# A change to a kernel

A Trainium2 kernel in raw Bass. Each change is traced through the code before it is run; then its result is given, and at the end why.

## The inputs

From the reference program:

~~~python
kernel_name = 'mk_prb_d1_jaxref_r8_4bef2e'
_drawn_inputs = setup_inputs
def setup_inputs(seed: int=0):
    np.random.seed(seed)
    _w = jnp.asarray
    def _L0_attn_setup():
        import jax, jax.numpy as jnp
        import numpy as np
        N_HEAD = 16
        HEAD_SIZE = 128
        EMBED = 128
        MULTI_HEAD_SIZE = HEAD_SIZE // N_HEAD
        B, S = (4, 256)
        key = jax.random.key(seed)
        k1, k2, k3, k4 = jax.random.split(key, 4)
        x = jax.random.normal(k1, (B, S, EMBED), dtype=jnp.float32)
        w_qkv = jax.random.normal(k2, (3 * HEAD_SIZE, EMBED), dtype=jnp.float32) * 0.02
        w_proj = jax.random.normal(k3, (EMBED, HEAD_SIZE), dtype=jnp.float32) * 0.02
        b_proj = jax.random.normal(k4, (EMBED,), dtype=jnp.float32) * 0.02
        return {'x': x, 'w_qkv': w_qkv, 'w_proj': w_proj, 'b_proj': b_proj}
    _L0_attn_in = _L0_attn_setup()
    def _L0_ffn_setup():
        import jax, jax.numpy as jnp
        import numpy as np
        D_IN, D_H, D_OUT = (128, 128, 128)
        D_MOE = 512
        N_EXPERTS = 8
        TOP_K = 2
        key = jax.random.key(seed)
        ks = jax.random.split(key, 10)
        s = lambda d: 1.0 / np.sqrt(d)
        x = jax.random.normal(ks[0], (2, 256, D_IN), dtype=jnp.float32)
        W_in = jax.random.normal(ks[1], (D_IN, D_H), dtype=jnp.float32) * s(D_IN)
        b_in = jnp.zeros((D_H,), jnp.float32)
        W_gate = jax.random.normal(ks[2], (D_H, N_EXPERTS), dtype=jnp.float32) * s(D_H)
        b_gate = jnp.zeros((N_EXPERTS,), jnp.float32)
        W1 = jax.random.normal(ks[3], (N_EXPERTS, D_H, D_MOE), dtype=jnp.float32) * s(D_H)
        b1 = jnp.zeros((N_EXPERTS, D_MOE), jnp.float32)
        W2 = jax.random.normal(ks[4], (N_EXPERTS, D_MOE, D_H), dtype=jnp.float32) * s(D_MOE)
        b2 = jnp.zeros((N_EXPERTS, D_H), jnp.float32)
        W_out = jax.random.normal(ks[5], (D_H, D_OUT), dtype=jnp.float32) * s(D_H)
        b_out = jnp.zeros((D_OUT,), jnp.float32)
        return {'x': x, 'W_in': W_in, 'b_in': b_in, 'W_gate': W_gate, 'b_gate': b_gate, 'W1': W1, 'b1': b1, 'W2': W2, 'b2': b2, 'W_out': W_out, 'b_out': b_out}
    _L0_ffn_in = _L0_ffn_setup()
    _d = {'L0_attn_x': _L0_attn_in['x'], 'L0_attn_w_qkv': _L0_attn_in['w_qkv'], 'L0_attn_w_proj': _L0_attn_in['w_proj'], 'L0_attn_b_proj': _L0_attn_in['b_proj'], 'L0_ffn_W_in': _L0_ffn_in['W_in'], 'L0_ffn_b_in': _L0_ffn_in['b_in'], 'L0_ffn_W_gate': _L0_ffn_in['W_gate'], 'L0_ffn_b_gate': _L0_ffn_in['b_gate'], 'L0_ffn_W1': _L0_ffn_in['W1'], 'L0_ffn_b1': _L0_ffn_in['b1'], 'L0_ffn_W2': _L0_ffn_in['W2'], 'L0_ffn_b2': _L0_ffn_in['b2'], 'L0_ffn_W_out': _L0_ffn_in['W_out'], 'L0_ffn_b_out': _L0_ffn_in['b_out']}
    _x0 = _d['L0_attn_x']
    _d['L0_attn_x'] = jax.random.normal(jax.random.fold_in(jax.random.key(seed), 1), (1, 2048, 128), dtype=_x0.dtype)
    del _x0
    return _d
def setup_inputs(seed=0):
    import zlib
    import numpy as np
    out = dict(_drawn_inputs(seed))
    spreads = {'L0_ffn_b_in': (0.0, 0.1),
     'L0_ffn_b_gate': (0.0, 0.1),
     'L0_ffn_b1': (0.0, 0.492),
     'L0_ffn_b2': (0.0, 0.356),
     'L0_ffn_b_out': (0.0, 0.1)}
    factors = {'L0_attn_w_qkv': 8.0, 'L0_attn_w_proj': 8.0, 'L0_attn_b_proj': 8.994}
    for name, (base, spread) in spreads.items():
        noise = np.random.default_rng([zlib.crc32(name.encode()), seed]).standard_normal(out[name].shape)
        drawn = base * np.exp(spread * noise) if base else spread * noise
        out[name] = jnp.asarray(drawn.astype(out[name].dtype))
    for name, factor in factors.items():
        out[name] = (out[name] * factor).astype(out[name].dtype)
    return out
~~~

## The kernel

This version passes the check below. Parts that the changes do not touch are left out, as marked.

~~~python
import concourse.bass as bass
from concourse import mybir
from contextlib import ExitStack
FP32 = mybir.dt.float32
FP32R = mybir.dt.float32r
I32 = mybir.dt.int32
ALU = mybir.AluOpType
ACT = mybir.ActivationFunctionType
AX = mybir.AxisListType
def attention_moe_kernel(nc, x, w_qkv, w_proj, b_proj, w_in, b_in, w_gate, b_gate,
                         w1, b1, w2, b2, w_out, b_out, out):
    P = 128
    S, D = x.shape[1], x.shape[2]
    NT = S // P
    NE, _, DM = w1.shape
    HC = DM // P
    BK = 512
    NR = S // BK
    TB = BK // P
    TOPK = 2
    SL = P
    MT = (TOPK * S + NE * (SL - 1)) // SL
    MS = MT + 1
    ER = 2 * DM + D + HC
    HW = D + NE
    HEADS = 16
    SCALE = 1.0 / float(D // HEADS) ** 0.5
    EPS = 1e-5
    LOWEST = -3.0e38
    GROUPS = [(0, 256), (256, 256), (512, 512), (1024, 512), (1536, 256), (1792, 256)]
    PRE = 3
    WHOLE = 0
    PAIR_STEP = [[4, 5, 5, 6], [1, 2, 2, 3, 3, 4, 4, 5], [1, 2, 4, 5, 7, 8, 10, 11], [1, 4, 7, 10], [1, 2, 3, 4], []]
    NG = len(GROUPS)
    SIZE = [n for _, n in GROUPS]
    CH = [BK // n for n in SIZE]
    STEPS = [NT // c for c in CH]
    FIRST = [sum(STEPS[:g]) for g in range(NG + 1)]
    TILES = [n // P for n in SIZE]
    PAIRS = [2 * t for t in TILES]
    FIRST_PAIR = [sum(PAIRS[:g]) for g in range(NG + 1)]
    ROUNDS = [t // 2 for t in TILES]
    FIRST_ROUND = [sum(ROUNDS[:g]) for g in range(NG + 1)]
    BASE_B = FIRST[PRE]
    LAST = FIRST[NG]
    PLAIN = FIRST[WHOLE]
    BY_DVE = [2, 2, 3, 3]
    NORMED = [sum(BY_DVE[:r + 1]) for r in range(NR)]
    def group_of(i):
        return max(g for g in range(NG) if FIRST[g] <= i)
    def pairs_at(g, k):
        return [m for m, at in enumerate(PAIR_STEP[g]) if at == k]
    def weighed_at(s):
        return [j for j in range(NT) if 5 + (13 * (j + 1)) // 8 == s]
    BLOCK_AT = {12: 0, 21: 1, 25: 2}
    ctx = ExitStack()
    with ctx:
        def sb(name, shape, dt=FP32):
            return ctx.enter_context(nc.sbuf_tensor(name, shape, dt))
        def sem(name):
            return ctx.enter_context(nc.semaphore(name))
        def raw(ap):
            return ap.bitcast(FP32)
        slots_in = nc.dram_tensor("slots_in", (MT * SL, D), FP32, kind="Internal").ap()
        slots_out = nc.dram_tensor("slots_out", (MT * SL, D), FP32, kind="Internal").ap()
        x_sb = sb("x_sb", [P, NT, D])
        xn = sb("xn", [P, NT, D])
        xn_hi = sb("xn_hi", [P, NT, D], FP32R)
        xn_lo = sb("xn_lo", [P, NT, D], FP32R)
        xnT_hi = sb("xnT_hi", [P, S], FP32R)
        xnT_lo = sb("xnT_lo", [P, S], FP32R)
        hl = sb("hl", [P, NT, HW])
        q_hi = sb("q_hi", [P, 2, BK], FP32R)
        q_lo = sb("q_lo", [P, 2, BK], FP32R)
        pf = sb("pf", [P, 3, BK])
        ph = sb("ph", [P, 3, BK], FP32R)
        pl = sb("pl", [P, 3, BK], FP32R)
        ut = sb("ut", [P, BK])
        o_sb = sb("o_sb", [P, 2, 2, D])
        wtab = sb("wtab", [P, NE, ER])
        wst = sb("wst", [P, 4, ER])
        mid = sb("mid", [P, 2, HC, SL])
        xg = sb("xg", [P, 8, D])
        xgT = sb("xgT", [P, 2, SL])
        y_sb = sb("y_sb", [P, 4, D])
        cT = sb("cT", [P, BK])
        ident = sb("ident", [P, HW])
        less0 = sb("less0", [P, P])
        tri = sb("tri", [P, P])
        ones = sb("ones", [P, P])
        w_raw = sb("w_raw", [P, 4, D])
        wdiff = sb("wdiff", [P, 3, D])
        w_in_raw = sb("w_in_raw", [P, D])
        b1_raw = sb("b1_raw", [NE * HC, P])
        winT = sb("winT", [P, D])
        mm_hi = sb("mm_hi", [P, D], FP32R)
        mm_lo = sb("mm_lo", [P, D], FP32R)
        hw_hi = sb("hw_hi", [P, HW], FP32R)
        hw_lo = sb("hw_lo", [P, HW], FP32R)
        wvT = sb("wvT", [P, D + 2])
        wpT = sb("wpT", [P, D])
        wo_sb = sb("wo_sb", [P, D])
        bsum = sb("bsum", [P, 2, D])
        bg_sb = sb("bg_sb", [P, NE])
        stats = sb("stats", [P, NT, 6])
        mv = sb("mv", [P, NT, 2])
        veps = sb("veps", [P, NT])
        std = sb("std", [P, NT])
        rstd = sb("rstd", [P, NT])
        newton = sb("newton", [P, NT])
        nmr = sb("nmr", [P, NT])
        part_max = sb("part_max", [P, 2, TB, 2])
        neg_max = sb("neg_max", [P, 2, TB])
        rinv = sb("rinv", [P, 2, 2])
        lg = sb("lg", [P, NT, NE])
        eq = sb("eq", [P, NT, NE])
        choice = sb("choice", [P, TOPK, NT, NE])
        slot_f = sb("slot_f", [P, TOPK, NT])
        both = sb("both", [P, NT, NE])
        desc = sb("desc", [P, NE])
        first_tile = sb("first_tile", [P, NE, NT])
        tot = sb("tot", [P, NE, NT])
        cum = sb("cum", [P, NE, NT])
        thr = sb("thr", [P, NT])
        over = sb("over", [P, NE, NT])
        tiles_e = sb("tiles_e", [P, NE])
        tiles_c = sb("tiles_c", [P, NE])
        tiles_x = sb("tiles_x", [P, NE])
        tile_no = sb("tile_no", [P, MS])
        cmp = sb("cmp", [P, MS, NE])
        texp_f = sb("texp_f", [P, MS])
        texp = sb("texp", [P, MS], I32)
        top1 = sb("top1", [P, NT])
        top2 = sb("top2", [P, NT])
        pick = sb("pick", [P, NT])
        gap = sb("gap", [P, NT])
        e2 = sb("e2", [P, NT])
        den = sb("den", [P, NT])
        gate1 = sb("gate1", [P, NT])
        gate2 = sb("gate2", [P, NT])
        slots = sb("slots", [P, TOPK, NT], I32)
        zero = wst[:, :, :].rearrange("p a n -> p (a n)")[:, 0:16 * D]
        z = wtab[:, 0:4, :].rearrange("p e n -> p (e n)")[:, 0:NT * TOPK * D].rearrange("p (j c d) -> p j c d", c=TOPK, d=D)
        ps = ctx.enter_context(nc.psum_tensor("ps", [P, 8, BK], FP32))
        MX, UB, MA, MB = 3, 5, 6, 7
        Z = {n: sem(n) for n in """
            qkv_loaded w_loaded b1_loaded wlate_loaded tab_loaded consts ones_ready zero_ready zeroed ln_link ln_std_in std_ready ln_bias_ready
            xn_ready xn_act_ready wdiff_ready wT_done wT_copied mm_lo_ready hw_done hw_hi_ready hw_lo_ready
            xT_done xT_hi xT_lo xnn_hi_ready xnn_lo_ready x_biased
            hl_done hl_ready route_link gap_ready e2_ready both_ready prefix_done prefix_read slots_ready experts_ready gates_ready
            scattered
            q_done q_hi_ready q_lo_ready max_done max_read neg_max_ready row_done row_ready
            st_done ph_done pf_done lo_done pv_done ut_copied out_done rinv_link o_ready proj_done x_added
            staged xgT_done xgT_ready l1_done mid_act_ready mid_dve_ready y_done y_ready
            z_weighed c_ready cT_done cT_copied wo_done moe_added stored
            """.split()}
        s_x = [sem(f"x_loaded{r}") for r in range(NR)]
        s_xg = [sem(f"xg_loaded{r}") for r in range(8)]
        s_y = [sem(f"y_stored{r}") for r in range(4)]
        s_z = [sem(f"z_loaded{j}") for j in range(NT)]
        def st_bank(i):
            return i % 3 if i < BASE_B else (i - BASE_B + 2) % 3
        def keys(i):
            g = group_of(i)
            k = i - FIRST[g]
            return [CH[g] * k + h for h in range(CH[g])]
        def cols(g, h):
            return slice(SIZE[g] * h, SIZE[g] * (h + 1))
        def pair_bank(g, m):
            return 2 + 2 * (m % 2) if g == 0 else MX
        def hl_banks(r):
            b = 4 if r == 0 else 0
            return ps[:, b:b + 2, 0:2 * HW].rearrange("p b (j n) -> p b j n", n=HW)
        def y_bank(t):
            return UB if t % 2 == 0 else MB
        block = ctx.enter_context(nc.Block())
        @block.sync
        def _(sp):
            xv = x.rearrange("o (p j) e -> p (o j) e", p=P)
            for r in range(NR):
                sp.dma_start(x_sb[:, TB * r:TB * (r + 1), :], xv[:, TB * r:TB * (r + 1), :]).then_inc(s_x[r], 16)
            def rows(v, n):
                return v.rearrange("(a n) -> a n", a=1).to_broadcast([P, n])
            sp.dma_start(b1_raw[:, :], b1.rearrange("e (c p) -> (e c) p", p=P)).then_inc(Z["b1_loaded"], 16)
            sp.dma_start(bg_sb[:, :], rows(b_gate, NE)).then_inc(Z["b1_loaded"], 16)
            sp.dma_start(bsum[:, 0, :], rows(b_proj, D)).then_inc(Z["wlate_loaded"], 16)
            sp.dma_start(bsum[:, 1, :], rows(b_out, D)).then_inc(Z["wlate_loaded"], 16)
            sp.dma_start(wo_sb[:, :], w_out).then_inc(Z["wlate_loaded"], 16)
            RZ = MT * SL // P
            zv = slots_in.rearrange("(p r) d -> p (r d)", p=P)
            sp.wait_ge(Z["zero_ready"], 1)
            sp.wait_ge(Z["w_loaded"], 16 * 4)
            sp.wait_ge(Z["b1_loaded"], 16 * 2)
            for a in range(0, RZ, 16):
                b = min(a + 16, RZ)
                sp.dma_start(zv[:, a * D:b * D], zero[:, 0:(b - a) * D]).then_inc(Z["zeroed"], 16)
            for e in range(NE):
                sp.dma_start(wtab[:, e, 0:DM], w1[e]).then_inc(Z["tab_loaded"], 16)
                sp.dma_start(wtab[:, e, DM:2 * DM].rearrange("p (c d) -> p c d", d=D),
                             w2[e].rearrange("(c p) d -> p c d", p=P)).then_inc(Z["tab_loaded"], 16)
            sp.dma_start(wtab[:, :, 2 * DM:2 * DM + D], b2.rearrange("(a e) d -> a e d", a=1).to_broadcast([P, NE, D])
                         ).then_inc(Z["tab_loaded"], 16)
            xg_src = slots_in.rearrange("(t p) d -> t p d", p=P)
            y_dst = slots_out.rearrange("(t p) d -> t p d", p=P)
            def load_xg(t):
                if t >= 8:
                    sp.wait_ge(Z["xgT_done"], t - 7)
                sp.dma_start(xg[:, t % 8, :], xg_src[t]).then_inc(s_xg[t % 8], 16)
            def store_y(t):
                sp.wait_ge(Z["y_ready"], t + 1)
                sp.dma_start(y_dst[t], y_sb[:, t % 4, :]).then_inc(s_y[t % 4], 16)
            sp.wait_ge(Z["scattered"], 16 * TOPK * NT)
            for t in range(8):
                load_xg(t)
            for t in range(MT):
                if 3 <= t < MT - 5:
                    load_xg(t + 5)
                store_y(t)
            ov = out.rearrange("o (p j) e -> p (o j) e", p=P)
            cuts = [TB * r for r in range(NR)] + [GROUPS[NG - 1][0] // P, NT]
            for a, b in zip(cuts, cuts[1:]):
                sp.wait_ge(Z["moe_added"], (b - 1) // TB + 1)
                sp.wait_ge(Z["x_added"], sum(q < P * b for q, _ in GROUPS))
                sp.dma_start(ov[:, a:b, :], x_sb[:, a:b, :]).then_inc(Z["stored"], 16)
            sp.wait_ge(Z["stored"], 16 * (NR + 1))
        @block.gpsimd
        def _(pool):
            pool.memset(ident[:, 0:P], 0.0).then_inc(Z["consts"], 1)
            pool.memset(xn[:, :, 0:1], 1.0).then_inc(Z["consts"], 1)
            pool.memset(wvT[:, D:D + 2], 0.0).then_inc(Z["consts"], 1)
            pool.wait_ge(Z["consts"], 3)
            pool.affine_select(out=ident[:, 0:P], in_=ident[:, 0:P], compare_op=ALU.not_equal, fill=1.0,
                               base=0, pattern=[[-1, P]], channel_multiplier=1).then_inc(Z["consts"], 1)
            pool.wait_ge(Z["consts"], 4)
            pool.tensor_copy(less0[:, :], ident[:, 0:P]).then_inc(Z["consts"], 1)
            pool.tensor_copy(wvT[:, D:D + 1], ident[:, 0:1]).then_inc(Z["consts"], 1)
            pool.wait_ge(Z["consts"], 6)
            pool.memset(less0[0:1, 1:P], -1.0).then_inc(Z["consts"], 1)
            pool.memset(less0[0:1, 0:1], 0.0).then_inc(Z["consts"], 1)
            pool.wait_ge(Z["qkv_loaded"], 16)
            pool.tensor_tensor(wdiff[:, :, :], w_raw[:, 0:3, :], w_raw[:, 0:3, 0:1].to_broadcast([P, 3, D]),
                               ALU.subtract).then_inc(Z["wdiff_ready"], 1)
            pool.memset(first_tile[:, :, :], 1.0).then_inc(Z["consts"], 1)
            pool.iota(desc[:, :], pattern=[[-1, NE]], base=NE, channel_multiplier=0,
                      allow_small_or_imprecise_dtypes=True).then_inc(Z["consts"], 1)
            pool.iota(thr[:, :], pattern=[[SL, NT]], base=0, channel_multiplier=0,
                      allow_small_or_imprecise_dtypes=True).then_inc(Z["consts"], 1)
            pool.iota(tile_no[:, :], pattern=[[1, MS]], base=0, channel_multiplier=0,
                      allow_small_or_imprecise_dtypes=True).then_inc(Z["consts"], 1)
            pool.wait_ge(Z["consts"], 12)
            pool.wait_ge(Z["ones_ready"], 1)
            pool.affine_select(out=tri[:, :], in_=ones[:, :], compare_op=ALU.is_gt, fill=0.0,
                               base=0, pattern=[[1, P]], channel_multiplier=-1).then_inc(Z["consts"], 1)
            pool.affine_select(out=first_tile[:, :, :], in_=first_tile[:, :, :], compare_op=ALU.is_gt, fill=0.0,
                               base=0, pattern=[[0, NE], [1, NT]], channel_multiplier=0).then_inc(Z["consts"], 1)
# ... lines 256 to 268 left out
            def load_experts(first, n):
                _, values = nc.values_load_multi_w_load_instructions(
                    texp[0:1, first:first + n], engines=[pool.engine], min_val=0, max_val=NE - 1,
                    skip_runtime_bounds_check_because="a count of experts that is clamped to the last one")
                experts.update({first + k: v for k, v in enumerate(values)})
            def stage(t):
                if t >= 4:
                    pool.wait_ge(Z["y_ready"], t - 3)
                pool.tensor_copy(wst[:, t % 4, :], wtab[:, bass.ds(experts[t], 1), :].rearrange("p a n -> p (a n)")
                                 ).then_inc(Z["staged"], 1)
            pool.wait_ge(Z["zeroed"], 16 * 3)
            pool.wait_ge(Z["slots_ready"], 1)
            def scatter(j):
                for c in range(TOPK):
                    pool.indirect_dma_start(out=slots_in, out_offset=bass.IndirectOffsetOnAxis(ap=slots[:, c, j:j + 1], axis=0),
                                            in_=hl[:, j, 0:D], in_offset=None).then_inc(Z["scattered"], 16)
# ... lines 285 to 307 left out
        def _(act):
# ... lines 309 to 324 left out
            def normalise(r):
                for j in range(TB * r + BY_DVE[r], TB * (r + 1)):
                    act.activation(xn[:, j, 1:D], x_sb[:, j, 1:D], ACT.Identity, bias=nmr[:, j:j + 1],
                                   scale=rstd[:, j:j + 1]).then_inc(Z["xn_act_ready"], 1)
            def xT_high(r):
                act.wait_ge(Z["xT_done"], r + 1)
                act.activation(xnT_hi[:, BK * r:BK * (r + 1)], ps[:, r, :], ACT.Copy).then_inc(Z["xT_hi"], 1)
            def hl_copy(r):
                act.wait_ge(Z["hl_done"], r + 1)
                act.activation(hl[:, TB * r:TB * (r + 1), :].rearrange("p (b j) n -> p b j n", b=2), hl_banks(r),
                               ACT.Copy).then_inc(Z["hl_ready"], 1)
# ... lines 336 to 347 left out
            def q_high(g):
                act.wait_ge(Z["q_done"], g + 1)
                act.activation(q_hi[:, g % 2, 0:SIZE[g]], ps[:, MA, 0:SIZE[g]], ACT.Copy).then_inc(Z["q_hi_ready"], 1)
            def row(g):
                act.wait_ge(Z["row_done"], g + 1)
                act.activation(q_hi[0:1, g % 2, 0:SIZE[g]], ps[0:1, MA, 0:SIZE[g]], ACT.Copy).then_inc(Z["row_ready"], 1)
# ... lines 354 to 359 left out
            def step(i):
                act.wait_ge(Z["st_done"], i + 1)
                if i >= 3:
                    act.wait_ge(Z["pv_done"], i - 2)
                if i >= PLAIN:
                    act.activation(ph[:, i % 3, :], ps[:, st_bank(i), :], ACT.Exp).then_inc(Z["ph_done"], 1)
                act.activation(pf[:, i % 3, :], ps[:, st_bank(i), :], ACT.Exp).then_inc(Z["pf_done"], 1)
            def copy_u(g):
                n = SIZE[g]
                act.wait_ge(Z["pv_done"], FIRST[g + 1])
                if g >= 1:
                    act.wait_ge(Z["out_done"], FIRST_ROUND[g])
                act.activation(ut[:, 0:n].rearrange("e (p j) -> e j p", j=NT),
                               ps[:, UB, 0:n].rearrange("e (j p) -> e j p", j=NT), ACT.Copy).then_inc(Z["ut_copied"], 1)
            def beside(g, k):
                if k == 0 and g + 1 < NG:
                    q_high(g + 1)
                if k == 1 and g not in (0, PRE):
                    copy_u(g - 1)
            def before(g, k):
                if k == STEPS[g] - 1 and g + 1 < NG:
                    row(g + 1)
            for g in range(PRE):
                for k in range(STEPS[g]):
                    before(g, k)
# ... lines 385 to 389 left out
            def xgT_copy(t):
                act.wait_ge(Z["xgT_done"], t + 1)
                if t >= 2:
                    act.wait_ge(Z["l1_done"], 2 * (t - 1))
                act.activation(xgT[:, t % 2, :], ps[:, 4, 0:SL], ACT.Copy).then_inc(Z["xgT_ready"], 1)
            def mid_relu(t):
                act.wait_ge(Z["l1_done"], 2 * t + 1)
                if t >= 2:
                    act.wait_ge(Z["y_done"], t - 1)
                for c in range(2):
                    last = act.activation(mid[:, t % 2, c, :], ps[:, 2 * (t % 2), SL * c:SL * (c + 1)], ACT.Relu,
                                          bias=wst[:, t % 4, 2 * DM + D + c:2 * DM + D + c + 1])
                last.then_inc(Z["mid_act_ready"], 1)
            xgT_copy(0)
            copy_u(PRE - 1)
            xgT_copy(1)
            mid_relu(0)
# ... lines 407 to 413 left out
            def weigh(j):
                act.wait_ge(s_z[j], 32)
                act.activation(z[:, j, 0, :], z[:, j, 0, :], ACT.Copy, scale=gate1[:, j:j + 1]).then_inc(Z["z_weighed"], 1)
            def cT_copy(b):
                act.wait_ge(Z["cT_done"], b + 1)
                if b >= 1:
                    act.wait_ge(Z["wo_done"], b)
                act.activation(cT[:, :], ps[:, MX, :], ACT.Copy).then_inc(Z["cT_copied"], 1)
            act.wait_ge(Z["gates_ready"], 1)
            for g in range(PRE, NG):
                for k in range(STEPS[g]):
                    s = FIRST[g] + k - BASE_B
# ... lines 426 to 429 left out
                    for j in weighed_at(s):
                        weigh(j)
                    if s in BLOCK_AT:
                        cT_copy(BLOCK_AT[s])
            copy_u(NG - 1)
            cT_copy(NR - 1)
        @block.vector
        def _(dve):
            count = {"ln": 0, "route": 0, "rinv": 0}
            def link(key, inst):
                count[key] += 1
                s = Z[key + "_link"]
                inst.then_inc(s, 1)
                dve.wait_ge(s, count[key])
            dve.memset(ones[:, :], 1.0).then_inc(Z["ones_ready"], 1)
            dve.memset(zero, 0.0).then_inc(Z["zero_ready"], 1)
            def ln_stats(r):
                dve.wait_ge(s_x[r], 16)
                for j in range(TB * r, TB * (r + 1)):
                    dve.bn_stats(stats[:, j, :], x_sb[:, j, :]).then_inc(Z["ln_link"], 1)
                    count["ln"] += 1
# ... lines 451 to 469 left out
            def normalise(r):
                for j in range(TB * r, TB * r + BY_DVE[r]):
                    dve.tensor_scalar(xn[:, j, 1:D], x_sb[:, j, 1:D], mv[:, j, 0:1], rstd[:, j:j + 1],
                                      ALU.subtract, ALU.mult).then_inc(Z["xn_ready"], 1)
            def xT_low(r):
                at = slice(BK * r, BK * (r + 1))
                dve.wait_ge(Z["xT_hi"], r + 1)
                dve.tensor_tensor(xnT_lo[:, at], ps[:, r, :], raw(xnT_hi[:, at]), ALU.subtract).then_inc(Z["xT_lo"], 1)
# ... lines 478 to 488 left out
            def q_low(g):
                dve.wait_ge(Z["q_hi_ready"], g + 1)
                dve.tensor_tensor(q_lo[:, g % 2, 0:SIZE[g]], ps[:, MA, 0:SIZE[g]], raw(q_hi[:, g % 2, 0:SIZE[g]]),
                                  ALU.subtract).then_inc(Z["q_lo_ready"], 1)
            def pair_max(g, m):
                b = pair_bank(g, m)
                dve.wait_ge(Z["max_done"], FIRST_PAIR[g] + m + 1)
                dve.tensor_reduce(part_max[:, g % 2, m // 2, m % 2:m % 2 + 1], ps[:, b:b + 2, :], AX.XY,
                                  ALU.max).then_inc(Z["max_read"], 1)
            def row_max(g):
                dve.wait_ge(Z["max_read"], FIRST_PAIR[g + 1])
                dve.tensor_reduce(neg_max[:, g % 2, 0:TILES[g]], part_max[:, g % 2, 0:TILES[g], :], AX.X, ALU.max,
                                  negate=True).then_inc(Z["neg_max_ready"], 1)
            def low(i):
                dve.wait_ge(Z["pf_done"], i + 1)
                dve.tensor_tensor(pl[:, i % 3, :], pf[:, i % 3, :], raw(ph[:, i % 3, :]), ALU.subtract).then_inc(Z["lo_done"], 1)
            def scale_out(g, r):
                n = FIRST_ROUND[g] + r
                at = ps[:, MA, 0:2 * (D + 2)].rearrange("q (k d) -> q k d", d=D + 2)
                dve.wait_ge(Z["out_done"], n + 1)
                link("rinv", dve.reciprocal(rinv[:, n % 2, :], at[:, :, D]))
                if n >= 2:
                    dve.wait_ge(Z["proj_done"], n - 1)
                dve.tensor_tensor(o_sb[:, n % 2, :, :], at[:, :, 0:D], rinv[:, n % 2, :].unsqueeze(2).to_broadcast([P, 2, D]),
                                  ALU.mult).then_inc(Z["o_ready"], 1)
            def add_out(g):
                first = GROUPS[g][0] // P
                at = x_sb[:, first:first + TILES[g], :]
                dve.wait_ge(Z["proj_done"], FIRST_ROUND[g + 1])
                if g == 0:
                    dve.wait_ge(Z["x_biased"], 1 + NT)
                return dve.tensor_tensor(at, ps[:, MB, 0:SIZE[g]].rearrange("p (j e) -> p j e", e=D), at, ALU.add)
            every = (slice(None),) * 3
            def bc_e(t):
                return t[:, :].unsqueeze(2).to_broadcast([P, NT, NE])
            def pick_first(c):
                link("route", dve.tensor_tensor(eq[every], eq[every], desc[:, :].unsqueeze(1).to_broadcast([P, NT, NE]), ALU.mult))
                link("route", dve.tensor_reduce(pick[:, :], eq[every], AX.X, ALU.max))
                return dve.tensor_tensor(choice[:, c, :, :], eq[every], bc_e(pick), ALU.is_equal)
            def route_first():
                dve.wait_ge(Z["hl_ready"], NR)
                dve.wait_ge(Z["b1_loaded"], 16 * 2)
                link("route", dve.tensor_tensor(lg[every], hl[:, :, D:HW], bg_sb[:, :].unsqueeze(1).to_broadcast([P, NT, NE]), ALU.add))
                link("route", dve.tensor_reduce(top1[:, :], lg[every], AX.X, ALU.max))
                link("route", dve.tensor_tensor(eq[every], lg[every], bc_e(top1), ALU.is_equal))
                link("route", pick_first(0))
            def route_second():
                link("route", dve.scalar_tensor_tensor(out=lg[every], in0=choice[:, 0, :, :], scalar=LOWEST, in1=lg[every],
                                                       op0=ALU.mult, op1=ALU.add))
                link("route", dve.tensor_reduce(top2[:, :], lg[every], AX.X, ALU.max))
                link("route", dve.tensor_tensor(eq[every], lg[every], bc_e(top2), ALU.is_equal))
                dve.tensor_tensor(gap[:, :], top2[:, :], top1[:, :], ALU.subtract).then_inc(Z["gap_ready"], 1)
                link("route", pick_first(1))
                dve.tensor_tensor(both[every], choice[:, 0, :, :], choice[:, 1, :, :], ALU.add).then_inc(Z["both_ready"], 1)
# ... lines 543 to 563 left out
            def route_experts():
                link("route", dve.tensor_tensor(cmp[every], tile_no[:, :].unsqueeze(2).to_broadcast([P, MS, NE]),
                                                tiles_c[:, :].unsqueeze(1).to_broadcast([P, MS, NE]), ALU.is_ge))
                link("route", dve.tensor_reduce(texp_f[:, :], cmp[every], AX.X, ALU.add))
                dve.tensor_scalar(texp[:, :], texp_f[:, :], float(NE - 1), None, ALU.min).then_inc(Z["experts_ready"], 1)
            def route_gates():
                dve.wait_ge(Z["e2_ready"], 1)
                link("route", dve.tensor_scalar(den[:, :], e2[:, :], 1.0, None, ALU.add))
                link("route", dve.reciprocal(gate1[:, :], den[:, :]))
                dve.tensor_tensor(gate2[:, :], e2[:, :], gate1[:, :], ALU.mult).then_inc(Z["gates_ready"], 1)
# ... lines 574 to 580 left out
            def tail(g, k):
                if k in (2, 4) and (k - 2) // 2 < ROUNDS[g - 1]:
                    scale_out(g - 1, (k - 2) // 2)
                if k == 1 + 2 * ROUNDS[g - 1]:
                    add_out(g - 1).then_inc(Z["x_added"], 1)
            for g in range(PRE):
                for k in range(STEPS[g]):
                    if FIRST[g] + k >= PLAIN:
                        low(FIRST[g] + k)
                    for m in pairs_at(g, k):
                        pair_max(g + 1, m)
                    if k == PAIR_STEP[g][-1]:
                        row_max(g + 1)
                    if k == 0:
# ... lines 595 to 603 left out
            def mid_relu(t):
                dve.wait_ge(Z["l1_done"], 2 * t + 2)
                if t >= 2:
                    dve.wait_ge(Z["y_done"], t - 1)
                for c in range(2, HC):
                    last = dve.tensor_scalar(mid[:, t % 2, c, :], ps[:, 2 * (t % 2) + 1, SL * (c - 2):SL * (c - 1)],
                                             wst[:, t % 4, 2 * DM + D + c:2 * DM + D + c + 1], 0.0, ALU.add, ALU.max)
                last.then_inc(Z["mid_dve_ready"], 1)
            def y_add(t):
                dve.wait_ge(Z["y_done"], t + 1)
                if t >= 4:
                    dve.wait_ge(s_y[t % 4], 16 * (t // 4))
                dve.tensor_tensor(y_sb[:, t % 4, :], ps[:, y_bank(t), 0:D], wst[:, t % 4, 2 * DM:2 * DM + D],
                                  ALU.add).then_inc(Z["y_ready"], 1)
            mid_relu(0)
            for t in range(MT):
                if t + 1 < MT:
                    mid_relu(t + 1)
                if t == 0:
                    for r in range(ROUNDS[PRE - 1]):
                        scale_out(PRE - 1, r)
                if t == 1:
                    add_out(PRE - 1).then_inc(Z["x_added"], 1)
                y_add(t)
            def combine(j):
                dve.wait_ge(Z["z_weighed"], j + 1)
                dve.scalar_tensor_tensor(out=z[:, j, 0, :], in0=z[:, j, 1, :], scalar=gate2[:, j:j + 1],
                                         in1=z[:, j, 0, :], op0=ALU.mult, op1=ALU.add).then_inc(Z["c_ready"], 1)
            def moe_add(b):
                at = x_sb[:, TB * b:TB * (b + 1), :]
                dve.wait_ge(Z["wo_done"], b + 1)
                dve.wait_ge(Z["x_added"], min(NG - 1, sum(q < BK * (b + 1) for q, _ in GROUPS)))
                dve.tensor_tensor(at, ps[:, MX + 1, :].rearrange("p (j e) -> p j e", e=D), at, ALU.add).then_inc(Z["moe_added"], 1)
            for g in range(PRE, NG):
                for k in range(STEPS[g]):
                    i = FIRST[g] + k
                    s = i - BASE_B
                    low(i)
                    for m in pairs_at(g, k):
                        pair_max(g + 1, m)
                    if g + 1 < NG and k == PAIR_STEP[g][-1]:
                        row_max(g + 1)
                    if k == 0 and g + 1 < NG:
                        q_low(g + 1)
                    if g > PRE:
                        tail(g, k)
                    for j in weighed_at(s):
                        combine(j)
                    if s - 1 in BLOCK_AT:
                        moe_add(BLOCK_AT[s - 1])
            for r in range(ROUNDS[NG - 1]):
                scale_out(NG - 1, r)
# ... lines 656 to 659 left out
        def _(pe):
            def product(dst, lhs, rhs, start=True, stop=True):
                (lh, ll), (rh, rl) = lhs, rhs
                pe.matmul(dst, lh, rh, start=start, stop=False)
                pe.matmul(dst, ll, rh, start=False, stop=False)
                return pe.matmul(dst, lh, rl, start=False, stop=stop)
            pe.wait_ge(Z["ones_ready"], 1)
            def keep_warm(n, b=0):
                for k in range(n):
                    pe.matmul(ps[:, b, 0:P], ones[:, :], ones[:, :], start=True, stop=True)
# ... lines 670 to 681 left out
            def xn_transpose(r):
                pe.wait_ge(Z["xn_ready"], NORMED[r])
                pe.wait_ge(Z["xn_act_ready"], TB * (r + 1) - NORMED[r])
                for j in range(TB):
                    last = pe.transpose(ps[:, r, P * j:P * (j + 1)], xn[:, TB * r + j, :], ident[:, 0:P])
                last.then_inc(Z["xT_done"], 1)
            def project_in(r):
                pe.wait_ge(Z["xT_lo"], max(r + 1, 2))
                if r >= 2:
                    pe.wait_ge(Z["hl_ready"], r)
                for j in range(TB * r, TB * (r + 1)):
                    at = slice(P * j, P * (j + 1))
                    dst = hl_banks(r)[:, j % TB // 2, j % 2, :]
                    pe.matmul(dst, xnT_hi[:, at], hw_hi[:, :], start=True, stop=False)
                    pe.matmul(dst, xnT_hi[:, at], hw_lo[:, :], start=False, stop=False)
                    last = pe.matmul(dst, xnT_lo[:, at], hw_hi[:, :], start=False, stop=True)
                last.then_inc(Z["hl_done"], 1)
            def q_project(g):
                n = SIZE[g]
                p0 = GROUPS[g][0] // NT
                xq = [t[:, :].rearrange("e (j p) -> e j p", p=P)[:, :, p0:p0 + n // NT] for t in (xnT_hi, xnT_lo)]
                at = ps[:, MA, 0:n].rearrange("e (j p) -> e j p", j=NT)
                product(at, (mm_hi[:, :], mm_lo[:, :]), xq).then_inc(Z["q_done"], 1)
            def pair(g, m):
                t, half = m // 2, m % 2
                n = FIRST_PAIR[g] + m
                if g == 0 and n >= 2:
                    pe.wait_ge(Z["max_read"], n - 1)
                elif g > 0:
                    pe.wait_ge(Z["max_read"], n)
                for b in range(2):
                    at = BK * (2 * half + b)
                    last = pe.matmul(ps[:, pair_bank(g, m) + b, :], q_hi[:, g % 2, P * t:P * (t + 1)], xnT_hi[:, at:at + BK],
                                     start=True, stop=True)
                last.then_inc(Z["max_done"], 1)
            def max_row(g):
                pe.wait_ge(Z["neg_max_ready"], g + 1)
                for t in range(TILES[g]):
                    last = pe.transpose(ps[:, MA, P * t:P * (t + 1)], neg_max[:, g % 2, t:t + 1].to_broadcast([P, P]), ident[:, 0:P])
                last.then_inc(Z["row_done"], 1)
# ... lines 722 to 759 left out
            def values(i):
                g = group_of(i)
                first, final = i == FIRST[g], i == FIRST[g + 1] - 1
                dst = ps[:, UB, 0:SIZE[g]]
                if first and g == PRE:
                    pe.wait_ge(Z["y_ready"], MT)
                elif first and g > 0:
                    pe.wait_ge(Z["ut_copied"], g)
                if g < WHOLE:
                    pe.wait_ge(Z["pf_done"], i + 1)
                    for h, c in enumerate(keys(i)):
# ... lines 771 to 774 left out
                pe.wait_ge(Z["ph_done"], i - PLAIN + 1)
                if g == WHOLE:
                    pe.wait_ge(Z["xnn_lo_ready"], keys(i)[-1] // TB + 1)
                for h, c in enumerate(keys(i)):
# ... lines 779 to 785 left out
            def out_rows(g, r):
                n = FIRST_ROUND[g] + r
                pe.wait_ge(Z["ut_copied"], g + 1)
                if n >= 1:
                    pe.wait_ge(Z["o_ready"], n)
                if g == PRE - 1:
                    pe.wait_ge(Z["row_ready"], PRE + 1)
                else:
                    pe.wait_ge(Z["q_lo_ready"], min(NG, g + 3))
# ... lines 795 to 798 left out
            def project(g, r):
                n = FIRST_ROUND[g] + r
                pe.wait_ge(Z["o_ready"], n + 1)
                if r == 0:
                    pe.wait_ge(Z["x_added"], g)
                    if g == 0:
                        pe.wait_ge(Z["prefix_read"], 1)
                    if g == PRE:
                        pe.wait_ge(Z["y_ready"], MT)
                for k in range(2):
# ... lines 809 to 811 left out
            def prefix():
                pe.wait_ge(Z["both_ready"], 1)
                pe.wait_ge(Z["wT_copied"], 5)
                flat = both[:, :, :].rearrange("p j e -> p (j e)")
                pe.matmul(ps[:, MB, P:2 * P], tri[:, :], flat, start=True, stop=True)
                pe.matmul(ps[:, MB, 2 * P:3 * P], ones[:, :], flat, start=True, stop=True).then_inc(Z["prefix_done"], 1)
            def beside(g, k):
                if k == 0 and g + 1 < NG:
                    n = FIRST_ROUND[g] if g == PRE else FIRST_ROUND[max(g - 1, 0)]
                    if n > 0:
                        pe.wait_ge(Z["o_ready"], n)
                    q_project(g + 1)
                for m in pairs_at(g, k):
                    if m == 0:
                        pe.wait_ge(Z["q_hi_ready"], g + 2)
                    if g > PRE:
                        pe.wait_ge(Z["moe_added"], 1)
                    pair(g + 1, m)
            def before(g, k):
                if k == STEPS[g] - 1 and g + 1 < NG:
                    if FIRST_ROUND[g] > 0:
                        pe.wait_ge(Z["o_ready"], FIRST_ROUND[g])
                    max_row(g + 1)
            def after(g, k):
                for r in range(ROUNDS[g - 1]):
                    if k == 2 + 2 * r:
                        out_rows(g - 1, r)
                    if k == 3 + 2 * r:
                        project(g - 1, r)
            for g in range(PRE):
                for k in range(STEPS[g]):
                    i = FIRST[g] + k
# ... lines 844 to 852 left out
            def xg_transpose(t):
                pe.wait_ge(s_xg[t % 8], 16 * (t // 8 + 1))
                if t == 0:
                    pe.wait_ge(Z["max_read"], FIRST_PAIR[PRE + 1])
                else:
                    pe.wait_ge(Z["xgT_ready"], t)
                pe.transpose(ps[:, 4, 0:SL], xg[:, t % 8, :], ident[:, 0:P]).then_inc(Z["xgT_done"], 1)
# ... lines 860 to 872 left out
            def layer2(t):
                pe.wait_ge(Z["mid_act_ready"], t + 1)
                pe.wait_ge(Z["mid_dve_ready"], t + 1)
                if t == 0:
                    pe.wait_ge(Z["ut_copied"], PRE)
                elif t == 1:
                    pe.wait_ge(Z["x_added"], PRE)
                else:
                    pe.wait_ge(Z["y_ready"], t - 1)
# ... lines 882 to 890 left out
            for t in range(MT):
# ... lines 892 to 899 left out
                if t == 0:
                    for r in range(ROUNDS[PRE - 1]):
                        out_rows(PRE - 1, r)
                if t == 1:
                    for r in range(ROUNDS[PRE - 1]):
                        project(PRE - 1, r)
                layer2(t)
            def moe_transpose(b):
                pe.wait_ge(Z["c_ready"], TB * (b + 1))
                if b == 0:
                    pe.wait_ge(Z["max_read"], FIRST_PAIR[PRE + 2])
                else:
                    pe.wait_ge(Z["max_read"], FIRST_PAIR[NG])
                for j in range(TB):
                    last = pe.transpose(ps[:, MX, P * j:P * (j + 1)], z[:, TB * b + j, 0, :], ident[:, 0:P])
                last.then_inc(Z["cT_done"], 1)
            def moe_project(b):
                pe.wait_ge(Z["cT_copied"], b + 1)
                if b >= 1:
                    pe.wait_ge(Z["moe_added"], b)
                for j in range(TB):
                    last = pe.matmul(ps[:, MX + 1, P * j:P * (j + 1)], cT[:, P * j:P * (j + 1)], wo_sb[:, :], start=True, stop=True)
                last.then_inc(Z["wo_done"], 1)
            for g in range(PRE, NG):
                for k in range(STEPS[g]):
                    i = FIRST[g] + k
# ... lines 926 to 932 left out
                    beside(g, k)
                    if s in BLOCK_AT:
                        moe_transpose(BLOCK_AT[s])
                    if s - 1 in BLOCK_AT:
                        moe_project(BLOCK_AT[s - 1])
                    if s >= 2:
                        values(i - 2)
                    if g > PRE:
                        after(g, k)
            values(LAST - 2)
# ... lines 943 to 949 left out
_INS = ['L0_attn_x', 'L0_attn_w_qkv', 'L0_attn_w_proj', 'L0_attn_b_proj', 'L0_ffn_W_in', 'L0_ffn_b_in',
        'L0_ffn_W_gate', 'L0_ffn_b_gate', 'L0_ffn_W1', 'L0_ffn_b1', 'L0_ffn_W2', 'L0_ffn_b2', 'L0_ffn_W_out',
        'L0_ffn_b_out']
_OUTS = [((1, 2048, 128), 'float32')]
def kernel(**inputs):
# ... lines 955 to 960 left out
    for name in _INS:
        a = _np.ascontiguousarray(inputs[name])
        arrays[f"in_{name}_dram"] = a
        args.append(nc.dram_tensor(f"in_{name}_dram", a.shape, _mybir.dt.from_np(a.dtype), kind="ExternalInput").ap())
    for i, (shape, dtype) in enumerate(_OUTS):
        dt = _mybir.dt.from_np(_np.dtype(dtype))
        args.append(nc.dram_tensor(f"out_{i}_dram", shape, dt, kind="ExternalOutput").ap())
# ... lines 968 to 971 left out
~~~

## The check

Each version is built for the chip and then run in the instruction-level simulator with its race detector on. The run must end, and the outputs must be finite and agree with the reference within bounds. A version can fail by a data race, a semaphore race, a deadlock, NaN or inf, wrong values, a read of memory that it has not written, or a refusal by the build. The simulator fills memory that was never written with NaN and refuses most reads of bytes that still belong to an earlier tile.

## Change 1, to the kernel above

~~~diff
--- before.py
+++ after.py
@@ -27,10 +27,10 @@
     SCALE = 1.0 / float(D // HEADS) ** 0.5
     EPS = 1e-5
     LOWEST = -3.0e38
-    GROUPS = [(0, 256), (256, 256), (512, 512), (1024, 512), (1536, 256), (1792, 256)]
-    PRE = 3
-    WHOLE = 0
-    PAIR_STEP = [[4, 5, 5, 6], [1, 2, 2, 3, 3, 4, 4, 5], [1, 2, 4, 5, 7, 8, 10, 11], [1, 4, 7, 10], [1, 2, 3, 4], []]
+    GROUPS = [(0, 256), (256, 512), (768, 512), (1280, 512), (1792, 256)]
+    PRE = 2
+    WHOLE = 1
+    PAIR_STEP = [[3, 3, 4, 4, 5, 5, 6, 6], [1, 3, 5, 7, 9, 10, 11, 12], [1, 3, 5, 7, 9, 10, 11, 12], [1, 4, 7, 10], []]
     NG = len(GROUPS)
     SIZE = [n for _, n in GROUPS]
     CH = [BK // n for n in SIZE]
@@ -52,7 +52,7 @@
         return [m for m, at in enumerate(PAIR_STEP[g]) if at == k]
     def weighed_at(s):
         return [j for j in range(NT) if 5 + (13 * (j + 1)) // 8 == s]
-    BLOCK_AT = {12: 0, 21: 1, 25: 2}
+    BLOCK_AT = {13: 0, 28: 1, 37: 2}
     ctx = ExitStack()
     with ctx:
         def sb(name, shape, dt=FP32):
~~~

### Trace

1. Hunks.
 - `GROUPS` becomes five groups of 256, 512, 512, 512, 256 queries. `PRE` goes from 3 to 2 and `WHOLE` from 0 to 1. `PAIR_STEP` gets five rows. This touches q_hi/q_lo, part_max, PSUM banks 0-7 and every count derived from FIRST, FIRST_PAIR or FIRST_ROUND.
 - `BLOCK_AT` becomes {13: 0, 28: 1, 37: 2}. This moves the use of banks 3 and 4 by moe_transpose, cT_copy, moe_project and moe_add.

2. Derived numbers.
 - CH = 2,1,1,1,2; STEPS = 8,16,16,16,8; FIRST = 0,8,24,40,56,64.
 - TILES = 2,4,4,4,2; FIRST_PAIR = 0,4,12,20,28,32; FIRST_ROUND = 0,1,3,5,7,8.
 - BASE_B = 24, PLAIN = 8, LAST = 64, and s runs 0..39.
 - PAIR_STEP rows for groups 1-4 need 8, 8, 8, 4 entries and have them. The largest tile count is 4 = TB, so part_max and neg_max fit.

3. Does any row finish too late? Row 0 ends at k=6 of 8, so `row_max(1)` comes at k=6 and `max_row` at k=7. Rows 1 and 2 end at 12 of 16, row 3 at 10 of 16. At step 3 of group 0, pairs m=0 and 1 both use banks 3,4. The second waits `max_read` for n=5, which `pair_max` m=0 supplies, and no `low` stands in front on VectorE below PLAIN. No cycle appears.

4. WHOLE=1. In steps 0..7 ScalarE writes only pf, VectorE skips `low`, and values takes `if g < WHOLE` with `pf_done, i + 1`. Is there an off-by-eight? From i=8, `ph_done` is awaited at i-PLAIN+1, matching one increment per step from 8. The operands of the pf branch and the lo_done wait are left out. Slots: step(i) waits pv_done i-2, so values(i-3) has left pf[i%3] and ph[i%3].

5. st_bank. With BASE_B=32 the formula continued i%3, since 31 gave bank 1 and 32 gave bank 2. Now i=23 and i=24 both give bank 2. Does score 24 overwrite score 23 unread? Layer 1 of all 39 expert tiles lies between them. `xgT_copy(0)` follows every phase-A step on ScalarE, a strict FIFO by the Trainium skill's PSUM page. Its result feeds the transposed operand of layer 1, whose wait is left out. At the far end layer1(37) uses banks 2,3 and layer1(38) banks 0,1. `layer2` waits mid_act_ready and mid_dve_ready up to 38 on the PE queue before score 24, so banks 2,3 of layer1(37) have been read.

6. Expert phase with PRE=2.
 - xg_transpose(0) waits max_read FIRST_PAIR[3]=20; pairs 0..19 are issued by group 1's k=12.
 - copy_u(1) waits pv_done 24. layer2(0) waits ut_copied 2, meaning copy_u(0) and copy_u(1).
 - project(1,0) waits x_added 1, from tail k=3 of group 1. add_out(1) waits proj_done 3.
 - layer2(1) waits x_added 2, and VectorE issues add_out(1) before y_add(1). The counts meet.

7. MA reuse. out_rows(0) waits q_lo_ready 3, and q_low(2) belongs to k=0 of group 1. out_rows(1) waits row_ready 3. q_project(3) waits o_ready 3. out_rows(2) waits q_lo_ready 5, supplied at k=0 of group 3. Each producer precedes its wait.

8. Phase-B banks 3,4.
 - Pairs for group 3 fall at s=1..12, and moe_transpose(0) at s=13 waits max_read 28. c_ready 4 comes from j=3 at s=11.
 - moe_project(0) and moe_add(0) are at s=14. Pairs for group 4 fall at s=17,20,23,26 and wait moe_added 1.
 - Block 1 at s=28 waits max_read 32, complete at 26; c_ready 8 is from s=18.
 - Block 2 at s=37 needs c_ready 12, from s=24.

9. Does moe_add wait on an add_out issued later on its own queue? b=0 needs x_added 2, already met. b=1 needs starts below 1024 (0, 256, 768), so 3; add_out(2) is at s=16+5=21, before s=29. b=2 needs 4; add_out(3) is at s=32+5=37, one step before s=38. Its project(3,1) is issued on the PE at s=37, after a moe_transpose whose inputs are ready. The margin is one step, and it holds. b=3 needs min(4,5)=4.

10. Output. The cuts are 0,4,8,12,14,16, five stores, matching `16 * (NR + 1)`. x_added waits are 2,3,4,4,5. Tiles 8..11 need groups 2 and 3, hence 4. The last group touches only tiles 14,15, so the store of 12..13 is safe.

11. Left out are the placement of the routing calls and prefix inside the phase-A loops, which now have 24 steps and no group 2. project(0) waits prefix_read at group 1 k=3, the same global step 11 as before, so prefix by then is not displaced. A call pinned to group 2 would be lost, but no printed line shows one.

12. Weighing: no printed count, bank or slot fails. The riskiest new access is the bank 2 reuse at i=24, closed by layer2's `mid_act_ready` waits; next is moe_add(2), closed by add_out(3) at s=37. The forecast is a pass, with the hidden schedule as the remaining doubt.

Verdict before the run: it passes the check (chance of passing: 76 in 100).

### Result

The version passed the check. It also gave the right result on a Trainium2 chip.

## Why change 1 passed

A near version deadlocked:

~~~text
DeadlockException: Deadlock detected!
simulate(): machine quiescent with 44 timeline(s) still parked — deadlock:
  core 0 I-1526: parked on SemWait { wait: SyncWait { sync_type: semaphore, id: 148, ant_name: Some("st_done"), wait_mode: sem_ge_imm, wait_value: Some(63), wait_reg: None }, receive_overhead_ns: 4 }
  core 0 I-2208: parked on SemWait { wait: SyncWait { sync_type: semaphore, id: 158, ant_name: Some("x_added"), wait_mode: sem_ge_imm, wait_value: Some(4), wait_reg: None }, receive_overhead_ns: 7 }
[cut]
~~~

From that version to this one:

~~~diff
--- before.py
+++ after.py
@@ -53,5 +53,5 @@
     def weighed_at(s):
         return [j for j in range(NT) if 5 + (13 * (j + 1)) // 8 == s]
-    BLOCK_AT = {13: 0, 28: 1, 33: 2}
+    BLOCK_AT = {13: 0, 28: 1, 37: 2}
     ctx = ExitStack()
     with ctx:
~~~

The place that the near version tests is `moe_add(2)`. It waits `x_added` for `min(NG - 1, sum(q < BK * (b + 1) ...))`; starts 0, 256, 768 and 1280 lie below 1536, so it waits for 4. The fourth increment is `add_out(3)`, issued on the same VectorE queue by `tail(4, 5)`. FIRST[4] is 56 and BASE_B is 24, so that is s = 37. With `BLOCK_AT` `37: 2`, `moe_add(2)` runs at s = 38, one step later, and the wait can be met.

The near version's `33: 2` puts `moe_add(2)` at s = 34, three steps before `add_out(3)`. The queue would then wait on an increment behind itself. The message fits: an instruction parked on `x_added` 4, likely `moe_add(2)`, since the message names no engine. The ScalarE wait on `st_done` 63 is likely downstream: with VectorE held at i = 58, `low(59)` is never issued, so values and later scores stop.

The rule comes from the code: a wait on a strict-FIFO queue, as the Trainium skill's PSUM page describes VectorE, must not stand in front of its only producer on that queue. For the other new risk, bank 2 holding scores 23 and 24, the expert phase lies between.

The trace in hindsight. Step 9 decided it: it asked whether `moe_add` waits on an `add_out` issued later on its own queue and found the one-step margin, s = 37 against 38. The near version shows the deadlock when that margin is lost. Step 12 ranked the bank 2 reuse above this wait, though the near run failed on `x_added`. Steps 5, 6, 7 and 11 rest partly on left-out lines (layer 1's wait, the phase-A calls of `tail`, `after` and `q_low`, the routing calls). The simulator pass and the correct chip result settle those doubts for this version.

To carry over. When query groups are regrouped and hand-placed steps such as `BLOCK_AT` move with them, compute for every wait the step at which its last needed increment is issued, and check that on a shared in-order queue the increment comes first.
